# A change to a kernel

A Trainium2 kernel in raw Bass. Each change is traced through the code before it is run; then its result is given, and at the end why.

## The inputs

From the reference program:

~~~python
kernel_name = 'mk_prb_d1_jaxref_r4_4aa810'
~~~

The reference program's inputs, by name, type and shape:

~~~text
L0_attn_hidden_states: float32 [4, 1024, 512]
L0_attn_Wq: float32 [512, 2048]
L0_attn_bq: float32 [2048]
L0_attn_Wcmp: float32 [512, 1]
L0_attn_bcmp: float32 [1]
L0_attn_Wk: float32 [512, 128]
L0_attn_bk: float32 [128]
L0_attn_Wv: float32 [512, 128]
L0_attn_bv: float32 [128]
L0_attn_Wlk: float32 [512, 2048]
L0_attn_blk: float32 [2048]
L0_attn_Wlv: float32 [512, 2048]
L0_attn_blv: float32 [2048]
L0_attn_qn_w: float32 [128]
L0_attn_kn_w: float32 [128]
L0_attn_Wo: float32 [2048, 512]
L0_attn_bo: float32 [512]
L0_ffn_input2: float32 [512, 512]
L0_ffn_scale: float32 []
L0_ffn_scale1: float32 []
~~~

## The kernel

This version passes the check below. Parts that the changes do not touch are left out, as marked.

~~~python
from contextlib import ExitStack
import concourse.bass as bass
from concourse import mybir
F32 = mybir.dt.float32
F32R = mybir.dt.float32r
BF16 = mybir.dt.bfloat16
F8 = mybir.dt.float8e4
ALU = mybir.AluOpType
ACT = mybir.ActivationFunctionType
NB, SEQ, HID, NH, D = 4, 1024, 512, 16, 128
NT = SEQ // 128
KT = HID // 128
# ... lines 13 to 18 stand in the diff
RMS_EPS = 128 * 1e-6
SQD = float(D) ** 0.5
XR, QR = 4, 2
C_ID, C_MK, C_MG, C_SEL, C_M32, C_N = 0, 128, 512, 640, 672, 704
AHEAD = 9
FIRST_TILES = 7
FIRST, LAST = -AHEAD, NU + 6
SIGNALS = (
# ... lines 27 to 35 stand in the diff
def units_of(u):
    return [u] if u % 8 == 0 else [u - 1, u] if u % 2 == 0 else [u, u - 1]
def width(u):
    return 32 * (u % 8 + 1)
def nloc(u):
    return 128 if u % 8 == 0 else 256
# ... lines 42 to 47 left out
def tile_base(t):
    return t - AHEAD if t < 8 else 14 + 6 * (t - 8) if t < 16 else 64 * (t // 8 - 1) + 9 + 7 * (t % 8)
LAGS = {"stats": (0, 0, 0), "power": (0, 0, 0), "norm": (1, 1, 1), "turn": (2, 2, 3), "hi": (2, 2, 3), "lo": (2, 2, 3),
        "max": (2, 2, 3), "ew": (3, 3, 4), "wm": (3, 3, 4), "et": (3, 4, 8), "park": (3, 3, 4)}
BLOCK_LAGS = {"kv": (4, 5, 7), "put": (4, 5, 7), "rope": (5, 5, 7), "turn": (6, 7, 9), "hi": (6, 7, 9), "lo": (6, 7, 9)}
def tile_at(s, stage):
    for t in range(NTT):
        early = 2 if stage == "et" and t >= 8 and t % 8 == 7 else 0
        if tile_base(t) + LAGS[stage][min(t // 4, 2)] - early == s:
            return t
    return None
def block_at(s, stage):
    for k in range(NTT // 4):
        late = 2 if k >= 2 and k % 2 == 0 else 0
        if tile_base(4 * k + 3) + BLOCK_LAGS[stage][min(k, 2)] + late == s:
# ... lines 63 to 70 stand in the diff
def ffn_at(s, lag):
    for t in range(NTT):
        if ffn_base(t) + lag == s:
            return t
    return None
def weight_chunks():
    out = [("w", 0, c, c - AHEAD) for c in range(6)]
# ... lines 78 to 84 left out
CHUNKS = weight_chunks()
# ... lines 86 to 93 left out
def build(nc, x, Wq, bq, Wcmp, bcmp, Wk, bk, Wv, bv, Wlk, blk, Wlv, blv, qnw, knw, Wo, bo,
# ... lines 95 to 100 left out
    with ctx:
        S = {name: ctx.enter_context(nc.semaphore("s_" + name)) for name in SIGNALS}
        xh = sb("xh", [128, NT, KT, 128], F32R)
        xl = sb("xl", [128, NT, KT, 128], F32R)
        xsh = sb("xsh", [128, KT, 128], F32R)
        xsl = sb("xsl", [128, KT, 128], F32R)
        ini = sb("ini", [128, 2, 512])
        wr = sb("wr", [128, 2, 512])
        wh = sb("wh", [128, 2, KT, 768], F32R)
        wl = sb("wl", [128, 2, KT, 768], F32R)
        woh = sb("woh", [128, 2, 512], F32R)
        wol = sb("wol", [128, 2, 512], F32R)
        acc = sb("acc", [128, NT, 512])
# ... lines 114 to 119 left out
        tA = sb("tA", [128, 2, NT, 64])
        tB = sb("tB", [128, 2, NT, 64])
        cA = sb("cA", [128, 2, 64])
        cB = sb("cB", [128, 2, 64])
        wqk = sb("wqk", [128, 64])
        P = sb("P", [128, 2, 2, 512])
# ... lines 126 to 140 left out
        a8 = sb("a8", [128, 4, 512], F8)
        b8 = sb("b8", [128, 4, 512], F8)
# ... lines 143 to 145 left out
        w2q = sb("w2q", [128, KT, 512], BF16)
        et = sb("et", [128, KT, 128])
        wkv = sb("wkv", [128, KT, 256])
# ... lines 149 to 151 left out
        wcb = sb("wcb", [128, 512])
        bob = sb("bob", [128, 512])
        br = sb("br", [128, 2, 2, 2, 128])
        cst = sb("cst", [128, C_N])
        minus1 = sb("minus1", [128, 128])
        junk = sb("junk", [128, 128], BF16)
# ... lines 158 to 165 stand in the diff
        eg = sb("eg", [128, 2, 128])
        wm = sb("wm", [128, 32])
        sm = sb("sm", [128, 16])
        smt = sb("smt", [128, 2, 12])
        st = sb("st", [128, 2, 12])
        mh = sb("mh", [128, 4])
# ... lines 172 to 179 left out
        isc = sb("isc", [128, 5])
        bcm = sb("bcm", [128, 1])
        wrow = P[:, 1, 0, 0:256]
# ... lines 183 to 185 left out
        bS2 = ctx.enter_context(nc.psum_tensor("bS", [128, 2, 512], F32))
# ... lines 187 to 195 left out
            return ap.bitcast(F32)
        def rows(t):
            return acc[:, t, :] if t < 8 else ini[:, t % 2, :]
        def rows_loaded(e, t):
            if t < 8:
                e.wait_ge(S["d_a%d" % t], 16)
# ... lines 202 to 208 stand in the diff
            p = 2 - u % 2
            return w[:, :, 0:p + 1:p, :]
        def logits_of(t):
            return (bY if t >= FIRST_TILES else bS[1])[:, 0:128]
        def out_of(u):
            return bQK if u == NU - 1 else bY
# ... lines 215 to 230 left out
        def weights_there(e, gi, parts):
            if gi < NG:
                e.wait_ge(S["split"], w_index(gi, parts[-1]) + 1)
            else:
                e.wait_ge(S["d_%s%d" % ("q" if parts[0] == 0 else "v", gi % 2)], 32 * len(parts) * (gi // 2 - 3))
        def wo_there(e, gi):
            if gi < NG:
                e.wait_ge(S["wolo"], o_index(gi, 1) + 1)
            else:
                e.wait_ge(S["d_h"], 64 * (gi - NG + 1))
        def run_sync(e):
            def load_chunk(q):
                kind, gi, c, _ = CHUNKS[q]
# ... lines 244 to 251 left out
                if kind == "o":
# ... lines 253 to 267 left out
            def keep_wo(gi, c):
                e.wait_ge(S["wolo"], o_index(gi, c) + 1)
                e.dma_start(kepto[gi, c, 0], f32(woh[:, c, :])).then_inc(S["d_ko"], 16)
                e.dma_start(kepto[gi, c, 1], f32(wol[:, c, :])).then_inc(S["d_ko"], 16)
            def fetch_w(gi, c):
# ... lines 273 to 277 left out
                landed = S["d_%s%d" % ("q" if c < 4 else "v", gi % 2)]
                for n, half in enumerate(w_halves(gi, c)):
                    e.dma_start(f32(half), kept_of(gi % NG, c, n)).then_inc(landed, 16)
            def fetch_wo(gi):
                e.wait_ge(S["wo"], 8 * gi)
                e.wait_ge(S["d_ko"], 16 * 4 * NG)
                for c in range(2):
                    e.dma_start(f32(woh[:, c, :]), kepto[gi % NG, c, 0]).then_inc(S["d_h"], 16)
                    e.dma_start(f32(wol[:, c, :]), kepto[gi % NG, c, 1]).then_inc(S["d_h"], 16)
            def load_bias(gi):
                g = gi % NG
                if gi >= 2:
                    e.wait_ge(S["raw"], 8 * (gi - 1))
                for j, w in enumerate((bq, blk)):
                    for h in range(2):
                        o = g * 256 + h * 128
                        src = w[o:o + 128].rearrange("(a d) -> a d", a=1).broadcast_to([128, 128])
# ... lines 295 to 314 stand in the diff
                e.wait_ge(S["init"], ffn_pos(t) + 1)
                e.dma_start(inis[t], ini[:, t % 2, :]).then_inc(S["d_is"], 16)
            def park_x(t):
                e.wait_ge(S["lo_x"], t + 1)
                e.dma_start(xs[t, 0], pair(f32(xsh[:, :, :]))).then_inc(S["d_xs"], 16)
                e.dma_start(xs[t, 1], pair(f32(xsl[:, :, :]))).then_inc(S["d_xs"], 16)
            def fetch_x(t):
                u = t // 8 * 64 - 8 + t % 8
                e.wait_ge(S["qk"], u + 1)
                e.wait_ge(S["v"], u + 1)
                e.wait_ge(S["d_xs"], 32 * (t - 7))
                e.dma_start(pair(f32(xh[:, t % 8])), xs[t, 0]).then_inc(S["d_r%d" % (t % 8)], 16)
                e.dma_start(pair(f32(xl[:, t % 8])), xs[t, 1]).then_inc(S["d_r%d" % (t % 8)], 16)
            def store(u):
# ... lines 329 to 337 stand in the diff
                for n, w in enumerate((a8, b8)):
# ... lines 339 to 359 stand in the diff
            load_acc(2)
            load_chunk(0)
            load_chunk(1)
            load_acc(3)
            load_acc(4)
            e.dma_start(wkv[:, :, 0:128], Wk.rearrange("(k p) n -> p k n", p=128)).then_inc(S["d_kv"], 16)
            e.dma_start(wkv[:, :, 128:256], Wv.rearrange("(k p) n -> p k n", p=128)).then_inc(S["d_kv"], 16)
            e.dma_start(bkv[:, 0:128], bk.rearrange("(a n) -> a n", a=1)).then_inc(S["d_kv"], 16)
            e.dma_start(bkv[:, 128:256], bv.rearrange("(a n) -> a n", a=1)).then_inc(S["d_kv"], 16)
# ... lines 369 to 373 left out
            e.dma_start(wrow[:, 0:128], bc(qnw, 128)).then_inc(S["d_t"], 16)
            e.dma_start(wrow[:, 128:256], bc(knw, 128)).then_inc(S["d_t"], 16)
            e.dma_start(tA[:, 1], tabs[0]).then_inc(S["d_t"], 16)
            e.dma_start(tB[:, 1], tabs[1]).then_inc(S["d_t"], 16)
            e.dma_start(cA[:, :, :], ctabs[0]).then_inc(S["d_t"], 16)
            e.dma_start(cB[:, :, :], ctabs[1]).then_inc(S["d_t"], 16)
            load_chunk(4)
            load_chunk(5)
            load_bias(0)
            e.dma_start(bob[:, :], bc(bo, 512)).then_inc(S["d_3"], 16)
            e.dma_start(blT[:, :], blv.rearrange("(h d) -> d h", d=128),
                        allow_slow_non_contiguous=True).then_inc(S["d_3"], 16)
            qnext = 6
# ... lines 387 to 394 stand in the diff
                    park_x(tile_at(s, "park"))
                if u6 is not None and (u6 // 8) % 8 == 7 and s < NU:
                    store(u6)
                if u8 is not None and (u8 // 8) % 8 == 7 and u8 + 8 < NU:
                    load_acc(u8 // 64 * 8 + 8 + u8 % 8)
# ... lines 400 to 404 left out
                for kind, gi, c, split_at in CHUNKS:
                    if kind == "w" and max(split_at, 0) + 2 == s:
                        keep(gi, c)
                    if kind == "o" and split_at + 2 == s:
                        keep_wo(gi, c)
                if s >= 56 and s % 8 < 6 and s // 8 + 1 < NU // 8:
                    fetch_w(s // 8 + 1, s % 8)
                if s % 8 == 6 and 0 < s // 8 + 1 < NU // 8:
                    load_bias(s // 8 + 1)
# ... lines 414 to 426 stand in the diff
                    load_ini(t)
            for u in range(NU - 7, NU):
# ... lines 429 to 435 stand in the diff
                if u < 8:
                    e.wait_ge(S["lo_x"], u + 1)
                elif u // 8 % NG == 0:
                    e.wait_ge(S["d_r%d" % (u % 8)], 32 * (u // 64))
            def proj_qk(u, half):
# ... lines 441 to 447 left out
                for kt in (0, 1) if half == 0 else (2, 3):
                    a, al = xh[:, i, kt, :], xl[:, i, kt, :]
                    b, bl = wh[:, w, kt, 0:512], wl[:, w, kt, 0:512]
                    e.matmul(bQK[:, :], a, b, start=kt == 0, stop=False)
                    e.matmul(bQK[:, :], a, bl, start=False, stop=False)
                    last = e.matmul(bQK[:, :], al, b, start=False, stop=kt == 3)
                if half == 1:
                    last.then_inc(S["qk"], 1)
            def proj_v(u):
# ... lines 457 to 462 left out
                for kt in range(KT):
                    a, al = xh[:, i, kt, :], xl[:, i, kt, :]
                    b, bl = wh[:, w, kt, 512:768], wl[:, w, kt, 512:768]
                    e.matmul(bVC[:, 0:256], a, b, start=kt == 0, stop=False)
                    e.matmul(bVC[:, 0:256], a, bl, start=False, stop=False)
                    last = e.matmul(bVC[:, 0:256], al, b, start=False, stop=kt == KT - 1)
# ... lines 469 to 477 left out
            def scores(u, h):
                b, i, C = u // 64, u % 8, width(u)
                if h == 0:
                    e.wait_ge(S["lo_qk"], u + 1)
                    if u == 0:
                        e.wait_ge(S["eg"], FIRST_TILES)
                    if b == 0 and i % 4 == 0:
                        e.wait_ge(S["lo_ck"], i // 4 + 1)
# ... lines 486 to 496 left out
            def turn_p(u):
                nb = u % 8 // 4 + 1
                for h in range(2):
# ... lines 500 to 509 left out
                    for n in range(nb):
# ... lines 511 to 535 left out
            def out_proj(u, h):
# ... lines 537 to 549 left out
                if h == 1:
                    last.then_inc(S["wo"], 1)
                    free["Y"] = ("acc", u + 1)
            def turn_x(t):
                e.wait_ge(S["xn"], t + 1)
                if free["T"]:
                    e.wait_ge(S[free["T"][0]], free["T"][1])
                for kt in range(KT):
                    last = e.transpose(bT[:, kt * 128:(kt + 1) * 128], xt[:, t % XR, kt * 128:(kt + 1) * 128], ident)
                last.then_inc(S["xt"], 1)
                free["T"] = ("lo_x", t + 1)
            def logits(t):
                e.wait_ge(S["dg"], t + 1)
                if t >= FIRST_TILES:
                    e.wait_ge(S[free["Y"][0]], free["Y"][1])
                    free["Y"] = ("eg", t + 1)
                elif t:
                    e.wait_ge(S["eg"], t)
                e.matmul(logits_of(t), minus1[:, :], dg[:, :], start=True, stop=True).then_inc(S["bc"], 1)
            def entries(t):
                e.wait_ge(S["wm"], t + 1)
# ... lines 571 to 573 left out
                for kt in range(KT):
                    last = e.matmul(entries_of(t)[:, kt * 32:(kt + 1) * 32], xt[:, t % XR, kt * 128:(kt + 1) * 128], wm[:, :],
                                    start=True, stop=True)
                last.then_inc(S["et"], 1)
                free[bank] = ("put_et", t + 1)
            def entries_ffn(t, f):
                e.wait_ge(S["wm"], t + 1)
                e.wait_ge(S[free["T"][0]], free["T"][1])
                e.wait_ge(S["q8"], 4 + ffn_pos(f) + 1)
                e.wait_ge(S[free["Y"][0]], free["Y"][1])
                for kt in range(KT):
                    c = slice(kt * 128, (kt + 1) * 128)
                    m = e.matmul(entries_of(t)[:, kt * 32:(kt + 1) * 32], xt[:, t % XR, c], wm[:, :], start=True, stop=True)
                    if kt == KT - 1:
                        m.then_inc(S["et"], 1)
                    last = e.matmul(bY[:, :], q8[:, ffn_pos(f) % QR, c], w2q[:, kt, :], start=kt == 0, stop=kt == KT - 1)
                last.then_inc(S["ff"], 1)
                free["T"] = ("put_et", t + 1)
                free["Y"] = ("init", ffn_pos(f) + 1)
            def ckv(k):
                e.wait_ge(S["put_et"], 4 * k + 4)
                e.wait_ge(S[free["Y"][0]], free["Y"][1])
                if k == 0:
                    e.wait_ge(S["d_kv"], 16 * 4)
                    e.wait_ge(S["nb"], 1)
                for kt in range(KT):
                    e.matmul(bY[:, 0:256], et[:, kt, :], wkv[:, kt, :], start=kt == 0, stop=False)
                e.matmul(bY[:, 0:256], minus1[0:1, :], bkv[:, :], start=False, stop=True).then_inc(S["kv"], 1)
                free["Y"] = ("lo_cv", k + 1)
            def turn_ck(k):
                e.wait_ge(S["cks"], k + 1)
                e.wait_ge(S[free["T"][0]], free["T"][1])
                e.transpose(bT[:, 0:128], ckr[:, 0:128], ident).then_inc(S["ct"], 1)
                free["T"] = ("lo_ck", k + 1)
            def ffn(t):
                e.wait_ge(S["q8"], 4 + ffn_pos(t) + 1)
                e.wait_ge(S[free["Y"][0]], free["Y"][1])
                for kt in range(KT):
                    last = e.matmul(bY[:, :], q8[:, ffn_pos(t) % QR, kt * 128:(kt + 1) * 128], w2q[:, kt, :],
                                    start=kt == 0, stop=kt == KT - 1)
                last.then_inc(S["ff"], 1)
                free["Y"] = ("init", ffn_pos(t) + 1)
            e.wait_ge(S["d_c"], 16)
            for s in range(FIRST, 0):
# ... lines 618 to 620 left out
                if tile_at(s, "et") is not None:
                    entries(tile_at(s, "et"))
                if block_at(s, "kv") is not None:
                    ckv(block_at(s, "kv"))
            for s in range(NU):
# ... lines 626 to 628 left out
                if block_at(s, "turn") is not None:
                    turn_ck(block_at(s, "turn"))
# ... lines 631 to 635 left out
                if block_at(s, "kv") is not None:
                    ckv(block_at(s, "kv"))
                if tile_at(s, "et") is not None and ffn_at(s, 3) is not None:
                    entries_ffn(tile_at(s, "et"), ffn_at(s, 3))
                elif tile_at(s, "et") is not None:
                    entries(tile_at(s, "et"))
                elif ffn_at(s, 3) is not None:
                    ffn(ffn_at(s, 3))
# ... lines 644 to 687 left out
        def run_scalar(e):
# ... lines 689 to 701 left out
            def hi_p(u):
                nb = u % 8 // 4 + 1
# ... lines 704 to 706 left out
                e.activation(flat(pch[:, 0:nb]), bP[1][:, 0:nb * 256], ACT.Copy).then_inc(S["hi_p"], 1)
# ... lines 708 to 744 left out
            def hi_c(u):
# ... lines 746 to 748 left out
                if u == 0:
                    e.wait_ge(S["bl"], 1)
# ... lines 751 to 754 left out
            def hi_wo(q):
                gi, c = CHUNKS[q][1:3]
                e.wait_ge(S["d_w%d" % (q % 2)], 16 * LANDED[q])
                if gi >= 1:
                    e.wait_ge(S["wo"], 8 * gi)
                    e.wait_ge(S["d_ko"], 64 * gi)
                e.activation(woh[:, c, :], wr[:, q % 2, :], ACT.Copy).then_inc(S["wohi"], 1)
            def hi_x(t):
                e.wait_ge(S["xt"], t + 1)
                if t >= 9:
                    e.wait_ge(S["d_xs"], 32 * (t - 8))
# ... lines 766 to 775 stand in the diff
                e.activation(b8[:, slot8(t), :], bT[:, :], ACT.Copy, scale=isc[:, 2:3],
                             saturate=False).then_inc(S["b8"], 1)
            def cast_w2(kt):
                e.wait_ge(S["d_u%d" % (kt % 3)], 16 * (kt // 3 + 1))
# ... lines 780 to 786 stand in the diff
                e.wait_ge(S["wl"], t + 1)
                if t == 0:
                    e.wait_ge(S["d_c"], 16)
                if t >= 1:
                    e.wait_ge(S["bc"], t)
                e.activation(dg[:, :], ident, ACT.Copy, scale=smt[:, t % 2, 2:3]).then_inc(S["dg"], 1)
            def exp_w(t):
                e.wait_ge(S["eg"], t + 1)
                if t >= 2:
                    e.wait_ge(S["wm"], t - 1)
                e.activation(eg[:, t % 2, :], eg[:, t % 2, :], ACT.Exp, scale=-1.0, bias=smt[:, t % 2, 3:4], accum_out=smt[:, t % 2, 4:5])
                e.activation(smt[:, t % 2, 5:6], smt[:, t % 2, 2:3], ACT.Exp, bias=smt[:, t % 2, 3:4]).then_inc(S["ew"], 1)
            def put_et(t):
                e.wait_ge(S["et"], t + 1)
                if t >= 4:
                    e.wait_ge(S["kv"], t // 4)
                e.activation(et[:, :, (t % 4) * 32:(t % 4 + 1) * 32], entries_of(t).rearrange("p (k c) -> p k c", k=KT),
# ... lines 804 to 815 left out
            def hi_ck(k):
# ... lines 817 to 820 left out
                c = slice((k % 2) * 128, (k % 2 + 1) * 128)
                if b == 0:
                    dst = qkh[:, :, 3 + k % 2, :]
                    src = bT[:, 0:128].unsqueeze(1).broadcast_to([128, 2, 128])
# ... lines 825 to 827 left out
            e.dma_start(wcb[:, :], Wcmp.rearrange("n a -> a n").broadcast_to([128, 512])).then_inc(S["d_g"], 16)
            e.dma_start(bcm[:, :], bc(bcmp, 1)).then_inc(S["d_g"], 16)
            e.dma_start(isc[:, 0:1], bc(sc0, 1)).then_inc(S["d_s"], 16)
            e.dma_start(isc[:, 1:2], bc(sc1, 1)).then_inc(S["d_s"], 16)
            e.wait_ge(S["ones"], 1)
            e.activation(junk[:, 0:1], mh[:, 0:1], ACT.Exp)
            for s in range(FIRST, 0):
                if tile_at(s, "ew") is not None:
                    exp_w(tile_at(s, "ew"))
                if tile_at(s, "hi") is not None:
                    hi_x(tile_at(s, "hi"))
                    cast_x(tile_at(s, "hi"))
                if tile_at(s, "norm") is not None:
                    diagonal(tile_at(s, "norm"))
                if tile_at(s, "et") is not None:
                    put_et(tile_at(s, "et"))
                if block_at(s, "put") is not None:
                    put_kv(block_at(s, "put"))
            for s in range(NU):
# ... lines 847 to 849 left out
                if block_at(s, "hi") is not None:
                    hi_ck(block_at(s, "hi"))
                if tile_at(s, "hi") is not None:
                    hi_x(tile_at(s, "hi"))
                    cast_x(tile_at(s, "hi"))
                if block_at(s, "put") is not None:
                    put_kv(block_at(s, "put"))
                if tile_at(s, "et") is not None:
                    put_et(tile_at(s, "et"))
# ... lines 859 to 884 left out
                if s in W2_STEPS:
                    cast_w2(W2_STEPS.index(s))
# ... lines 887 to 911 left out
        def run_vector(e):
# ... lines 913 to 935 left out
            def neg_r(u):
                e.wait_ge(S["r4"], u + 1)
                e.tensor_scalar(ngr[:, u % 4], r4[:, u % 4, 0:4:2], -1.0, None, ALU.mult,
                                ALU.bypass).then_inc(S["ngr"], 1)
            def mask_cmp(u):
                d_ = bS2[:, :, 256 + width(u) - 32:256 + width(u)]
                e.wait_ge(S["s"], 2 * u + 2)
                e.tensor_tensor(d_, d_, cst[:, C_M32:C_M32 + 32].unsqueeze(1).broadcast_to([128, 2, 32]),
# ... lines 944 to 953 left out
            def neg_max(u):
# ... lines 955 to 960 left out
                else:
                    e.wait_ge(S["r4"], u + 1)
                    by, first, r = -1.0, ALU.mult, r4[:, u % 4, 0:4:2]
                e.scalar_tensor_tensor(out=nm[:, u % 4], in0=m, scalar=by, in1=r.unsqueeze(2).broadcast_to([128, 2, 2]),
                                       op0=first, op1=ALU.mult).then_inc(S["nm"], 1)
# ... lines 966 to 977 left out
            def sums(u):
                e.wait_ge(S["s8"], u + 1)
                e.wait_ge(S["el"], 2 * u + 2)
                e.tensor_scalar(rs[:, u % 4], su[:, u % 4], 1e-9, None, ALU.max, ALU.bypass).then_inc(S["rs0"], 1)
            def inverse(u):
                e.wait_ge(S["s8"], u + 1)
                e.wait_ge(S["el"], 2 * u + 2)
                if u % 8 == 0:
                    e.wait_ge(S["rs0"], u // 8 + 1)
# ... lines 987 to 994 left out
            def add_out(u):
                a = acc[:, u % 8, :]
                e.wait_ge(S["wo"], u + 1)
                if (u // 8) % 8 != 0:
                    e.wait_ge(S["acc"], u - 7)
                elif u < 64:
                    e.wait_ge(S["xn"], u + 1)
                else:
                    e.wait_ge(S["bo"], u // 64 * 8 + u % 8 - 7)
                e.tensor_tensor(a, out_of(u)[:, :], a, ALU.add).then_inc(S["acc"], 1)
# ... lines 1005 to 1008 left out
            def norm_stats(t):
                rows_loaded(e, t)
                if t >= 2:
                    e.wait_ge(S["xn"], t - 1)
                e.bn_stats(st[:, t % 2, 0:6], rows(t)).then_inc(S["bs"], 1)
                e.wait_ge(S["bs"], t + 1)
                e.bn_aggr(st[:, t % 2, 6:8], st[:, t % 2, 0:6]).then_inc(S["ba"], 1)
                e.wait_ge(S["ba"], t + 1)
                e.tensor_scalar(st[:, t % 2, 8:9], st[:, t % 2, 7:8], 1e-5, None, ALU.add, ALU.bypass).then_inc(S["xv"], 1)
            def normalise(t):
                xs = xt[:, t % XR, :]
# ... lines 1020 to 1026 stand in the diff
                if t >= 2:
                    e.wait_ge(S["ew"], t - 1)
                e.tensor_tensor_reduce(junkd[:, :], xs, wcb[:, :], 1.0, bcm[:, 0:1], ALU.mult, ALU.add,
                                       smt[:, t % 2, 2:3]).then_inc(S["wl"], 1)
            def lo_x(t):
                hi, lo = (xh[:, t], xl[:, t]) if t < 8 else (xsh[:, :, :], xsl[:, :, :])
                e.wait_ge(S["b8"], t + 1)
                if t >= 9:
                    e.wait_ge(S["d_xs"], 32 * (t - 8))
                e.tensor_tensor(pair(lo), bT[:, :], f32(pair(hi)), ALU.subtract).then_inc(S["lo_x"], 1)
            def group_max(t):
                e.wait_ge(S["bc"], t + 1)
                if t >= 2:
                    e.wait_ge(S["ew"], t - 1)
                e.tensor_tensor_reduce(eg[:, t % 2, :], logits_of(t), cst[:, C_MG:C_MG + 128], 1.0, -GONE, ALU.add, ALU.min,
                                       smt[:, t % 2, 3:4]).then_inc(S["eg"], 1)
            def excess(n):
                if n < KT:
                    e.wait_ge(S["c8"], n + 1)
# ... lines 1046 to 1056 stand in the diff
                e.tensor_scalar(qb[:, :], b, 120.0, -120.0, ALU.min, ALU.max).then_inc(S["qb"], 1)
                e.wait_ge(S["qb"], n + 1)
                e.tensor_tensor(qb[:, :], b, qb[:, :], ALU.subtract).then_inc(S["qd"], 1)
            def rejoin(n):
                dst = w2q[:, n, :] if n < KT else q8[:, (n - KT) % QR, :]
                e.wait_ge(S["qd"], n + 1)
                if n >= KT + QR:
                    e.wait_ge(S["ff"], n - KT - QR + 1)
                e.scalar_tensor_tensor(out=dst, in0=qb[:, :], scalar=2.0, in1=qa[:, :], op0=ALU.mult,
                                       op1=ALU.add).then_inc(S["qs"], 1)
            def weights4(t):
                e.wait_ge(S["ew"], t + 1)
                e.reciprocal(smt[:, t % 2, 10:11], smt[:, t % 2, 4:5]).then_inc(S["re"], 1)
                e.wait_ge(S["re"], t + 1)
                if t >= 1:
                    e.wait_ge(S["et"], t)
                e.tensor_scalar(wm[:, :], cst[:, C_SEL:C_SEL + 32], smt[:, t % 2, 10:11], smt[:, t % 2, 5:6], ALU.mult,
                                ALU.mult).then_inc(S["wm"], 1)
# ... lines 1075 to 1081 stand in the diff
                e.scalar_tensor_tensor(out=a, in0=bY[:, :], scalar=isc[:, 4:5], in1=a, op0=ALU.mult,
                                       op1=ALU.add).then_inc(S["init"], 1)
            def lo_p(u):
                n = (u % 8 // 4 + 1) * 256
                e.wait_ge(S["hi_p"], u + 1)
                nb = u % 8 // 4 + 1
                e.tensor_tensor(flat(pcl[:, 0:nb]), bP[1][:, 0:n], f32(flat(pch[:, 0:nb])),
                                ALU.subtract).then_inc(S["lo_p"], 1)
            def lo_cv(k):
                b = k // 2
                e.wait_ge(S["css"], k + 1)
                e.tensor_tensor(cvl[:, b % 2, k % 2, :], bY[:, 128:256], f32(cvh[:, b % 2, k % 2, :]),
                                ALU.subtract).then_inc(S["lo_cv"], 1)
            def rope_ck(k):
# ... lines 1096 to 1102 stand in the diff
                e.tensor_tensor(ckr[:, 64:128], ckr[:, 64:128], wqk[:, :], ALU.mult).then_inc(S["crest"], 1)
                e.wait_ge(S["cm"], k + 1)
                e.tensor_tensor(ckr[:, 0:64], ct[:, 0, :], ct[:, 1, :], ALU.add).then_inc(S["cadd"], 1)
                e.wait_ge(S["ckp"], k + 1)
                e.wait_ge(S["cadd"], k + 1)
                e.wait_ge(S["crest"], k + 1)
                e.tensor_scalar(ckr[:, 0:128], ckr[:, 0:128], sm[:, 14:15], None, ALU.mult,
                                ALU.bypass).then_inc(S["cks"], 1)
            def lo_ck(k):
                e.wait_ge(S["hi_ck"], k + 1)
                if k < 2:
                    lo, hi = qkl[:, :, 3 + k, :], qkh[:, :, 3 + k, :]
                    src = bT[:, 0:128].unsqueeze(1).broadcast_to([128, 2, 128])
                else:
                    c = slice((k % 2) * 128, (k % 2 + 1) * 128)
                    lo, hi, src = ckl[:, c], ckh[:, c], bT[:, 0:128]
                e.tensor_tensor(lo, src, f32(hi), ALU.subtract).then_inc(S["lo_ck"], 1)
            for s in range(FIRST, 0):
                if tile_at(s, "stats") is not None:
                    norm_stats(tile_at(s, "stats"))
                if s == FIRST + 1:
                    e.wait_ge(S["d_s"], 16 * 2)
                    e.tensor_scalar(isc[:, 2:4], isc[:, 0:2], 0.5, None, ALU.mult, ALU.bypass)
                    e.reciprocal(sm[:, 14:16], isc[:, 0:2]).then_inc(S["rsc"], 1)
                    e.wait_ge(S["rsc"], 1)
                    e.tensor_tensor(isc[:, 4:5], sm[:, 14:15], sm[:, 15:16], ALU.mult).then_inc(S["isc"], 1)
                if s == FIRST + 1:
                    e.wait_ge(S["d_g"], 16 * 2)
                if s == FIRST + 2:
                    e.wait_ge(S["d_c"], 16)
# ... lines 1133 to 1138 stand in the diff
                    normalise(tile_at(s, "norm"))
                if tile_at(s, "max") is not None:
                    group_max(tile_at(s, "max"))
# ... lines 1142 to 1149 stand in the diff
                    lo_ck(block_at(s, "lo"))
                if u2 is not None:
                    mask_max(u2, 0)
                    mask_cmp(u2)
                    max8(u2, 0)
                    mask_max(u2, 1)
# ... lines 1156 to 1162 left out
                if ffn_at(s, 3) is not None:
                    init(ffn_at(s, 3))
                if block_at(s, "put") is not None:
                    lo_cv(block_at(s, "put"))
# ... lines 1167 to 1194 left out
                if tile_at(s, "wm") is not None:
                    weights4(tile_at(s, "wm"))
                if block_at(s, "rope") is not None:
                    rope_ck(block_at(s, "rope"))
# ... lines 1199 to 1204 left out
                if ffn_at(s, 0) is not None:
                    excess(KT + ffn_pos(ffn_at(s, 0)))
                if ffn_at(s, 1) is not None:
                    rejoin(KT + ffn_pos(ffn_at(s, 1)))
                if s - 1 in W2_STEPS:
                    excess(W2_STEPS.index(s - 1))
                    rejoin(W2_STEPS.index(s - 1))
                if s == 0:
                    e.wait_ge(S["d_3"], 32)
                    e.tensor_scalar(blT[:, :], blT[:, :], 0.5, None, ALU.mult, ALU.bypass).then_inc(S["bl"], 1)
# ... lines 1215 to 1242 left out
        def run_gpsimd(e):
# ... lines 1244 to 1253 left out
            def power_ck(k):
                e.wait_ge(S["cke"], k + 1)
                e.tensor_tensor(sm[:, 14:15], sm[:, 13:14], mh[:, 0:1], ALU.pow).then_inc(S["ckp"], 1)
            def rope_rest(u):
                kr = raw[:, u % 2, :, 1, 64:128]
                e.wait_ge(S["sq"], u + 1)
                e.tensor_tensor(kr, kr, wqk[:, :].unsqueeze(1).broadcast_to([128, 2, 64]),
                                ALU.mult).then_inc(S["krest"], 1)
# ... lines 1262 to 1268 left out
            def normalise_p(u, h):
# ... lines 1270 to 1276 left out
                    e.wait_ge(S["rs"], u + 1)
                    e.wait_ge(S["sub"], u + 1)
                e.tensor_scalar(pl, pl, rs[:, u % 4, h, 1:2], 0.5, ALU.mult, ALU.mult)
                e.tensor_scalar(pc, pc, rs[:, u % 4, h, 0:1], 0.5, ALU.mult, ALU.mult).then_inc(S["norm"], 1)
            def rope_b(u):
                e.wait_ge(S["raw"], u + 1)
# ... lines 1283 to 1289 stand in the diff
                                           tB[:, :, u % 8, d_].unsqueeze(1).broadcast_to([128, 2, 2, 32]), ALU.mult)
                last.then_inc(S["t2"], 1)
                e.tensor_tensor(t1[:, :, :, :], raw[:, u % 2, :, :, 0:64],
                                tA[:, :, u % 8, :].unsqueeze(1).broadcast_to([128, 2, 2, 64]), ALU.mult).then_inc(S["t1"], 1)
            def split(q):
                _, gi, c, _ = CHUNKS[q]
# ... lines 1296 to 1302 left out
                e.tensor_scalar(h_, src, 1.0, 1.0, ALU.mult, ALU.mult).then_inc(S["sh"], 1)
                e.wait_ge(S["sh"], w_index(gi, c) + 1)
                e.tensor_tensor(l_, src, f32(h_), ALU.subtract).then_inc(S["split"], 1)
            def add_bo(t):
                a = acc[:, t % 8, :]
                if t < 8:
                    e.wait_ge(S["acc"], 56 + t + 1)
                    e.wait_ge(S["d_3"], 32)
                else:
                    e.wait_ge(S["d_a%d" % (t % 8)], 16 * (t // 8 + 1))
                e.tensor_tensor(a, a, bob[:, :], ALU.add).then_inc(S["bo0" if t < 8 else "bo"], 1)
            def quant_nan(n):
                dst = w2q[:, n, :] if n < KT else q8[:, (n - KT) % QR, :]
# ... lines 1316 to 1318 left out
                e.tensor_scalar(qn[:, :], dst, BIG / 450.0, 0.0, ALU.mult, ALU.mult).then_inc(S["qn"], 1)
                e.wait_ge(S["qn"], n + 1)
                e.tensor_tensor(dst, dst, qn[:, :], ALU.add).then_inc(S["q8"], 1)
            def new_ck(b, n):
                e.wait_ge(S["lo_ck"], 2 * b + n + 1)
                e.wait_ge(S["s"], 2 * (64 * b - 1) + 2)
                for dst, src in ((qkh, ckh), (qkl, ckl)):
# ... lines 1326 to 1351 stand in the diff
            e.wait_ge(S["ones"], 1)
            for s in range(FIRST, LAST):
                u0, u2 = unit_at(s, 0), unit_at(s, 2)
                if u2 is not None and u2 % 64 == 63 and u2 + 1 < NU:
                    new_ck(u2 // 64 + 1, 0)
                if u0 is not None:
# ... lines 1358 to 1361 left out
                if ffn_at(s, 2) is not None:
                    quant_nan(KT + ffn_pos(ffn_at(s, 2)))
                if s - 2 in W2_STEPS:
                    quant_nan(W2_STEPS.index(s - 2))
                if block_at(s, "rope") is not None:
                    power_ck(block_at(s, "rope"))
                if s < 0 and tile_at(s, "power") is not None:
                    power_x(tile_at(s, "power"))
                if s < 0:
# ... lines 1371 to 1376 stand in the diff
                    power_qk(u0)
                if u2 is not None:
                    keep_8(u2)
                    normalise_p(u2, 0)
                    normalise_p(u2, 1)
                if s >= 0 and tile_at(s, "power") is not None:
# ... lines 1383 to 1389 left out
                if s >= 64 and s // 64 < NB and 3 <= s % 64 < 11:
# ... lines 1391 to 1428 left out
def kernel(**inputs):
# ... lines 1430 to 1438 left out
    for name, v in given.items():
# ... lines 1440 to 1442 left out
        args.append(nc.dram_tensor("in_" + name, a.shape, mybir.dt.from_np(a.dtype), kind="ExternalInput").ap())
    out = nc.dram_tensor("out_0", (NB, SEQ, HID), F32, kind="ExternalOutput").ap()
# ... lines 1445 to 1447 left out
~~~

## The check

Each version is built for the chip and then run in the instruction-level simulator with its race detector on. The run must end, and the outputs must be finite and agree with the reference within bounds. A version can fail by a data race, a semaphore race, a deadlock, NaN or inf, wrong values, a read of memory that it has not written, or a refusal by the build. The simulator fills memory that was never written with NaN and refuses most reads of bytes that still belong to an earlier tile.

## Change 1, to the kernel above

~~~diff
--- before.py
+++ after.py
@@ -13,6 +13,7 @@
 NG = NH // 2
 NU = NB * NG * NT
 NTT = NB * NT
+NL = 16
 NEG = -1e30
 GONE = -3e38
 BIG = 3.4e38
@@ -27,9 +28,9 @@
     "tr qk v s ptl ptc c wo xt bc et kv ct ff "
     "kscale hi_qk pl hi_p lo_p lo_cv sq el es put_v hi_c wohi hi_x b8 ew put_et css hi_ck c8 "
     "lo_qk rs raw t1 krest add ngr mc m8 ttr mr nm lo_c acc wolo bs ba xv xn wl dg lo_x "
-    "eg re wm init nb cke cm crest cadd cks lo_ck bl rsc isc wk tab rs0 "
+    "eg re wm init nb cke cm crest cadd cks lo_ck bl rsc isc wk tab ctab rs0 "
     "r4 rstd ckp norm t2 sh split bo bo0 ones newck e8 s8 sub sqs qb qd qs qn q8 "
-    "d_c d_s d_g d_3 d_t d_kv d_w0 d_w1 d_k0 d_k1 d_ko d_q0 d_q1 d_v0 d_v1 d_h d_f d_e0 d_e1 d_e2 d_e3 d_80 d_81 d_82 d_b0 d_b1 d_xs d_i0 d_i1 d_is d_u0 d_u1 d_u2 "
+    "d_c d_s d_g d_3 d_t d_kv d_w0 d_w1 d_k0 d_k1 d_ko d_q0 d_q1 d_v0 d_v1 d_h d_f0 d_f1 d_e0 d_e1 d_e2 d_e3 d_80 d_81 d_82 d_b0 d_b1 d_xs d_i0 d_i1 d_is d_u0 d_u1 d_u2 "
     "d_r0 d_r1 d_r2 d_r3 d_r4 d_r5 d_r6 d_r7 "
     "d_a0 d_a1 d_a2 d_a3 d_a4 d_a5 d_a6 d_a7 d_o0 d_o1 d_o2 d_o3 d_o4 d_o5 d_o6 d_o7"
 ).split()
@@ -63,8 +64,8 @@
             return k
     return None
 def ffn_base(t):
-    return 64 * (NB - 1) + 6 + 7 * t if t < 8 else tile_base(t) + 5
-W2_STEPS = (5, 8, 10, 13)
+    return 64 * (NB - 1) + 2 + 7 * t // 2 if t < NL else tile_base(t) + 5
+W2_STEPS = (66, 68, 70, 72)
 FFN_ORDER = sorted(range(NTT), key=ffn_base)
 def ffn_pos(t):
     return FFN_ORDER.index(t)
@@ -158,8 +159,8 @@
         xs = nc.dram_tensor("xs", (NTT, 2, 128, 512), F32, kind="Internal").ap()
         kept = nc.dram_tensor("kept", (NG, 6, 2, 128, 512), F32, kind="Internal").ap()
         kepto = nc.dram_tensor("kepto", (NG, 2, 2, 128, 512), F32, kind="Internal").ap()
-        part = nc.dram_tensor("part", (NT, 128, 512), F32, kind="Internal").ap()
-        eights = nc.dram_tensor("eights", (NT, 2, 128, 512), F8, kind="Internal").ap()
+        part = nc.dram_tensor("part", (NL, 128, 512), F32, kind="Internal").ap()
+        eights = nc.dram_tensor("eights", (NL, 2, 128, 512), F8, kind="Internal").ap()
         inis = nc.dram_tensor("inis", (NTT, 128, 512), F32, kind="Internal").ap()
         junkd = sb("junkd", [128, 512], BF16)
         dg = sb("dg", [128, 128])
@@ -202,7 +203,7 @@
             else:
                 e.wait_ge(S["d_i%d" % (t % 2)], 16 * ((t - 8) // 2 + 1))
         def slot8(t):
-            return t % 4 if t < 8 else 3
+            return t % 4 if t < NL else 3
         def bc(ap, n):
             return ap.rearrange("(a n) -> a n", a=1).broadcast_to([128, n])
         def qk_of(w, u):
@@ -295,20 +296,23 @@
                         e.dma_start(br[:, gi % 2, h, j, :], src).then_inc(S["d_b%d" % (gi % 2)], 16)
             def load_acc(t):
                 i = t % 8
-                if t < 8:
-                    e.dma_start(acc[:, i, :], x[0, i * 128:(i + 1) * 128, :]).then_inc(S["d_a%d" % i], 16)
+                if t >= 8:
+                    e.wait_ge(S["d_o%d" % i], 16 * (t // 8))
+                if t < NL:
+                    e.dma_start(acc[:, i, :], x[t // 8, i * 128:(i + 1) * 128, :]).then_inc(S["d_a%d" % i], 16)
                     return
-                e.wait_ge(S["d_is"], 16 * (t - 7))
-                e.wait_ge(S["d_o%d" % i], 16 * (t // 8))
+                e.wait_ge(S["d_is"], 16 * (t - NL + 1))
                 e.dma_start(acc[:, i, :], inis[t]).then_inc(S["d_a%d" % i], 16)
             def load_w2(kt):
-                e.wait_ge(S["et"], kt % 3 + 6)
+                e.wait_ge(S["et"], kt % 3 + NL - 2)
                 if kt >= 3:
                     e.wait_ge(S["c8"], kt - 2)
                 e.dma_start(xt[:, kt % 3 + 1, :], W2[kt * 128:(kt + 1) * 128, :]).then_inc(S["d_u%d" % (kt % 3)], 16)
             def load_ini(t):
-                if t >= 10:
-                    e.wait_ge(S["d_is"], 16 * (t - 9))
+                if 10 <= t < NL + 2:
+                    e.wait_ge(S["xn"], t - 1)
+                if t >= NL + 2:
+                    e.wait_ge(S["d_is"], 16 * (t - NL - 1))
                 e.dma_start(ini[:, t % 2, :], x[t // 8, (t % 8) * 128:(t % 8 + 1) * 128, :]).then_inc(
                     S["d_i%d" % (t % 2)], 16)
             def park_ini(t):
@@ -329,9 +333,11 @@
                 b, i = u // 64, u % 8
                 if b == 0:
                     e.wait_ge(S["bo0"], i + 1)
-                    e.dma_start(part[i], acc[:, i, :]).then_inc(S["d_o%d" % i], 16)
+                else:
+                    e.wait_ge(S["acc"], u + 1)
+                if b < NL // 8:
+                    e.dma_start(part[8 * b + i], acc[:, i, :]).then_inc(S["d_o%d" % i], 16)
                     return
-                e.wait_ge(S["acc"], u + 1)
                 e.dma_start(out[b, i * 128:(i + 1) * 128, :], acc[:, i, :]).then_inc(S["d_o%d" % i], 16)
             def park_eights(t):
                 e.wait_ge(S["b8"], t + 1)
@@ -339,21 +345,21 @@
                     e.dma_start(eights[t, n], w[:, t % 4, :]).then_inc(S["d_e%d" % (t % 4)], 16)
             def fetch_eights(t):
                 if t < 3:
-                    e.wait_ge(S["d_e%d" % t], 64)
+                    e.wait_ge(S["d_e%d" % t], 8 * NL)
                 else:
                     e.wait_ge(S["qd"], KT + ffn_pos(t - 3) + 1)
                 for n, w in enumerate((a8, b8)):
                     e.dma_start(w[:, t % 3, :], eights[t, n]).then_inc(S["d_8%d" % (t % 3)], 16)
             def fetch_part(t):
-                e.wait_ge(S["d_o%d" % t], 16)
+                e.wait_ge(S["d_o%d" % (t % 8)], 16 * (t // 8 + 1))
                 if t < 2:
-                    e.wait_ge(S["d_is"], 16 * (NTT - 8))
+                    e.wait_ge(S["d_is"], 16 * (NTT - NL - 1 + t))
                 else:
-                    e.wait_ge(S["d_f"], 16 * (t - 1))
+                    e.wait_ge(S["d_f%d" % (t % 2)], 16 * (t // 2))
                 e.dma_start(ini[:, t % 2, :], part[t]).then_inc(S["d_i%d" % (t % 2)], 16)
             def store_whole(t):
                 e.wait_ge(S["init"], ffn_pos(t) + 1)
-                e.dma_start(out[0, t * 128:(t + 1) * 128, :], ini[:, t % 2, :]).then_inc(S["d_f"], 16)
+                e.dma_start(out[t // 8, t % 8 * 128:(t % 8 + 1) * 128, :], ini[:, t % 2, :]).then_inc(S["d_f%d" % (t % 2)], 16)
             load_acc(0)
             load_acc(1)
             e.dma_start(cst[:, :], consts).then_inc(S["d_c"], 16)
@@ -387,8 +393,8 @@
             for s in range(FIRST, LAST):
                 u6, u2 = unit_at(s, 7), unit_at(s, 2)
                 u8 = unit_at(s, 9)
-                if tile_at(s, "hi") is not None and tile_at(s, "hi") < 8:
-                    park_eights(tile_at(s, "hi"))
+                if tile_at(s - 1, "hi") is not None and tile_at(s - 1, "hi") < NL:
+                    park_eights(tile_at(s - 1, "hi"))
                 if 64 <= s < NU and s % 8 == 5:
                     fetch_wo(s // 8)
                 if tile_at(s, "park") is not None and tile_at(s, "park") >= 8:
@@ -414,13 +420,13 @@
                 if s + 2 in W2_STEPS:
                     load_w2(W2_STEPS.index(s + 2))
                 t = ffn_at(s, 5)
-                if t is not None and t >= 8:
+                if t is not None and t >= NL:
                     park_ini(t)
-                if t is not None and t < 8:
+                if t is not None and t < NL:
                     store_whole(t)
-                if ffn_at(s, -2) is not None and ffn_at(s, -2) < 8:
+                if ffn_at(s, -2) is not None and ffn_at(s, -2) < NL:
                     fetch_eights(ffn_at(s, -2))
-                if ffn_at(s, 1) is not None and ffn_at(s, 1) < 8:
+                if ffn_at(s, 1) is not None and ffn_at(s, 1) < NL:
                     fetch_part(ffn_at(s, 1))
                 t = tile_at(s + 1, "stats")
                 if t is not None and t >= 8:
@@ -429,7 +435,8 @@
                 store(u)
             for i in range(NT):
                 e.wait_ge(S["d_o%d" % i], 16 * NB)
-            e.wait_ge(S["d_f"], 16 * NT)
+            for n in range(2):
+                e.wait_ge(S["d_f%d" % n], 8 * NL)
         def run_tensor(e):
             free = {"T": None, "Y": None, "V": None}
             def x_there(u):
@@ -766,10 +773,10 @@
                 dst = xh[:, t] if t < 8 else xsh[:, :, :]
                 e.activation(pair(dst), bT[:, :], ACT.Copy).then_inc(S["hi_x"], 1)
             def cast_x(t):
-                if 4 <= t < 8:
-                    e.wait_ge(S["d_e%d" % (t % 4)], 32)
-                if t >= 8:
-                    e.wait_ge(S["qd"], KT + (ffn_pos(t - 1) + 1 if t > 8 else 0))
+                if 4 <= t < NL:
+                    e.wait_ge(S["d_e%d" % (t % 4)], 32 * (t // 4))
+                if t >= NL:
+                    e.wait_ge(S["qd"], KT + (ffn_pos(t - 1) + 1 if t > NL else 0))
                 if t == 0:
                     e.wait_ge(S["isc"], 1)
                 e.activation(a8[:, slot8(t), :], bT[:, :], ACT.Copy, scale=isc[:, 0:1], saturate=False)
@@ -780,7 +787,7 @@
                 if kt:
                     e.wait_ge(S["qd"], kt)
                 else:
-                    e.wait_ge(S["d_e3"], 64)
+                    e.wait_ge(S["d_e3"], 8 * NL)
                 e.activation(a8[:, 3, :], xt[:, kt % 3 + 1, :], ACT.Copy, scale=isc[:, 1:2], saturate=False)
                 e.activation(b8[:, 3, :], xt[:, kt % 3 + 1, :], ACT.Copy, scale=isc[:, 3:4], saturate=False).then_inc(S["c8"], 1)
             def diagonal(t):
@@ -1020,7 +1027,7 @@
                 e.wait_ge(S["rstd"], t + 1)
                 if t >= XR:
                     e.wait_ge(S["et"], t - XR + 1)
-                if 9 <= t < 12:
+                if NL + 1 <= t < NL + 4:
                     e.wait_ge(S["c8"], KT)
                 e.tensor_scalar(xs, rows(t), st[:, t % 2, 6:7], st[:, t % 2, 9:10], ALU.subtract, ALU.mult).then_inc(S["xn"], 1)
                 e.wait_ge(S["xn"], t + 1)
@@ -1046,11 +1053,11 @@
                     a, b = a8[:, 3, :], b8[:, 3, :]
                 else:
                     t = FFN_ORDER[n - KT]
-                    if t < 8:
+                    if t < NL:
                         e.wait_ge(S["d_8%d" % (t % 3)], 32 * (t // 3 + 1))
                     else:
                         e.wait_ge(S["b8"], t + 1)
-                    a, b = a8[:, t % 3 if t < 8 else 3, :], b8[:, t % 3 if t < 8 else 3, :]
+                    a, b = a8[:, t % 3 if t < NL else 3, :], b8[:, t % 3 if t < NL else 3, :]
                 if n:
                     e.wait_ge(S["qs"], n)
                 e.tensor_scalar(qa[:, :], a, 240.0, -240.0, ALU.min, ALU.max)
@@ -1075,7 +1082,7 @@
             def init(t):
                 a = ini[:, t % 2, :]
                 e.wait_ge(S["ff"], ffn_pos(t) + 1)
-                if t < 8:
+                if t < NL:
                     e.wait_ge(S["d_i%d" % (t % 2)], 16 * (t // 2 + NTT // 2 - 3))
                 else:
                     e.wait_ge(S["xn"], t + 1)
@@ -1096,7 +1103,7 @@
                 e.wait_ge(S["css"], k + 1)
                 e.tensor_scalar(sm[:, 13:14], sm[:, 12:13], RMS_EPS, None, ALU.add, ALU.bypass).then_inc(S["cke"], 1)
                 if k == 0:
-                    e.wait_ge(S["tab"], 1)
+                    e.wait_ge(S["ctab"], 1)
                 e.tensor_tensor(ct[:, 0, :], ckr[:, 0:64], cA[:, k % 2, :], ALU.mult)
                 e.tensor_tensor(ct[:, 1, 0:32], ckr[:, 32:64], cB[:, k % 2, 0:32], ALU.mult)
                 e.tensor_tensor(ct[:, 1, 32:64], ckr[:, 0:32], cB[:, k % 2, 32:64], ALU.mult).then_inc(S["cm"], 1)
@@ -1133,6 +1140,8 @@
                 if s == FIRST + 4:
                     e.wait_ge(S["d_kv"], 16 * 4)
                     e.tensor_scalar(bkv[:, :], bkv[:, :], -1.0, None, ALU.mult, ALU.bypass).then_inc(S["nb"], 1)
+                if block_at(s, "rope") is not None:
+                    rope_ck(block_at(s, "rope"))
                 if tile_at(s, "wm") is not None:
                     weights4(tile_at(s, "wm"))
                 if tile_at(s, "norm") is not None:
@@ -1142,8 +1151,6 @@
                     lo_x(tile_at(s, "lo"))
                 if block_at(s, "put") is not None:
                     lo_cv(block_at(s, "put"))
-                if block_at(s, "rope") is not None:
-                    rope_ck(block_at(s, "rope"))
             for s in range(NU):
                 u0, u1, u2, u3, u4, u5 = (unit_at(s, lag) for lag in range(6))
                 if block_at(s, "lo") is not None:
@@ -1283,7 +1290,7 @@
                 if u >= 1:
                     e.wait_ge(S["add"], u)
                 else:
-                    e.wait_ge(S["tab"], 1)
+                    e.wait_ge(S["tab"], 4)
                 for k in range(2):
                     d_, s_ = slice(32 * k, 32 * k + 32), slice(32 - 32 * k, 64 - 32 * k)
                     last = e.tensor_tensor(t2[:, :, :, d_], raw[:, u % 2, :, :, s_],
@@ -1326,26 +1333,28 @@
                     s_ = f32(src[:, n * 128:(n + 1) * 128]).unsqueeze(1).broadcast_to([128, 2, 128])
                     last = e.tensor_copy(dst[:, :, 3 + n, :], s_)
                 last.then_inc(S["newck"], 1)
+            def tables_ck():
+                e.wait_ge(S["d_t"], 16 * 6)
+                w = wrow[:, 128:256]
+                e.tensor_scalar(w, w, SQD, 1.0, ALU.mult, ALU.mult).then_inc(S["wk"], 1)
+                e.wait_ge(S["wk"], 1)
+                e.tensor_tensor(cA[:, :, :], cA[:, :, :], w[:, 0:64].unsqueeze(1).broadcast_to([128, 2, 64]), ALU.mult)
+                for k in range(2):
+                    d_, s_ = slice(32 * k, 32 * k + 32), slice(32 - 32 * k, 64 - 32 * k)
+                    e.tensor_tensor(cB[:, :, d_], cB[:, :, d_], w[:, s_].unsqueeze(1).broadcast_to([128, 2, 32]),
+                                    ALU.mult)
+                e.tensor_tensor(wqk[:, :], wrow[:, 64:128], wrow[:, 192:256], ALU.mult).then_inc(S["ctab"], 1)
             def tables():
                 b8_ = [128, NT, 64]
-                e.wait_ge(S["d_t"], 16 * 6)
                 for j in range(2):
                     w = wrow[:, j * 128:(j + 1) * 128]
                     if j:
-                        e.tensor_scalar(w, w, SQD, 1.0, ALU.mult, ALU.mult).then_inc(S["wk"], 1)
                         e.wait_ge(S["wk"], 1)
                     e.tensor_tensor(tA[:, j], tA[:, 1], w[:, 0:64].unsqueeze(1).broadcast_to(b8_), ALU.mult)
                     for k in range(2):
                         d_, s_ = slice(32 * k, 32 * k + 32), slice(32 - 32 * k, 64 - 32 * k)
                         e.tensor_tensor(tB[:, j, :, d_], tB[:, 1, :, d_],
-                                        w[:, s_].unsqueeze(1).broadcast_to([128, NT, 32]), ALU.mult)
-                w = wrow[:, 128:256]
-                e.tensor_tensor(cA[:, :, :], cA[:, :, :], w[:, 0:64].unsqueeze(1).broadcast_to([128, 2, 64]), ALU.mult)
-                for k in range(2):
-                    d_, s_ = slice(32 * k, 32 * k + 32), slice(32 - 32 * k, 64 - 32 * k)
-                    e.tensor_tensor(cB[:, :, d_], cB[:, :, d_], w[:, s_].unsqueeze(1).broadcast_to([128, 2, 32]),
-                                    ALU.mult)
-                e.tensor_tensor(wqk[:, :], wrow[:, 64:128], wrow[:, 192:256], ALU.mult).then_inc(S["tab"], 1)
+                                        w[:, s_].unsqueeze(1).broadcast_to([128, NT, 32]), ALU.mult).then_inc(S["tab"], 1)
             e.memset(minus1[:, :], -1.0)
             e.memset(sq[:, :, 128:129], RMS_EPS)
             e.memset(mh[:, :], -0.5).then_inc(S["ones"], 1)
@@ -1371,6 +1380,8 @@
                     for q, c in enumerate(CHUNKS):
                         if c[0] == "w" and c[3] == s:
                             split(q)
+                if s == -3:
+                    tables_ck()
                 if s == -2:
                     tables()
                 if u0 is not None:
~~~

### Trace

1. The hunks in order.
- `NL = 16` added; semaphores `ctab`, `d_f0`, `d_f1` replace `d_f`.
- `ffn_base`: tiles 0..15 deferred to `194 + 7*t//2`; `W2_STEPS` becomes (66, 68, 70, 72).
- DRAM `part` and `eights` grow to 16 entries.
- `slot8`: tiles below 16 use `a8`/`b8` slot `t % 4`.
- `load_acc`: tiles 8..15 load from `x`, after `d_o`.
- `load_w2`, `load_ini`: new counts on `et`, `xn`, `d_is`.
- `store`: batch 1 also goes to `part`.
- `fetch_eights`, `fetch_part`, `store_whole`: new counts on `d_e`, `d_o`, `d_is`, `d_f0/1`.
- Sync loop: `park_eights` one step later, for t < 16; final waits on `d_f0/1`.
- `cast_x`, `cast_w2`, `normalise`, `excess`, `init`: 8 becomes `NL`.
- `rope_ck` waits `ctab` and moves ahead of `weights4` in the prologue.
- `rope_b` waits `tab >= 4`; `tables` is split into `tables_ck` (s = -3) and `tables` (s = -2).

2. Schedule. `tile_base`: tiles 0..7 at -9..-2; 8..15 at 14, 20, ..., 56; 16..23 at 73, 80, ..., 122; 24..31 at 137..186. `ffn_base`: 16..31 at 78..191; 0..15 at 194, 197, 201, 204, ..., 243, 246. All values are distinct. The last `ffn(15)` is at 249 < `NU` = 256 and `store_whole(15)` at 251. `ffn_pos(t)` is t-16 for t ≥ 16 and 16+t below 16.

3. `d_e`. Each `park_eights` adds 32, four tiles per slot, total 128 = `8*NL`.
- `cast_x(4)` waits 32, `cast_x(15)` waits 96. Each is the full count of the previous park in that slot, and the next park needs `b8 >= t+1`, so no later increment can fill it.
- Does the delayed park block? Tile 3 has "hi" at -4 and is parked at -3; `cast_x(7)` comes at 0. Tile 0 is parked at -6; `cast_x(4)` is at -3. Tile 15 is parked at 60.
- `cast_w2(0)` at 66 waits `d_e3 >= 128`, after park 15.

4. `load_w2` into `xt` slots 1..3. kt = 0 waits `et >= 14`: tile 13, slot 1. kt = 1 waits for tile 14, slot 2; kt = 2 for tile 15, slot 3. Tile 15 "et" is at 56+8-2 = 62, and the loads are issued at 64, 66, 68, 70. kt = 3 waits `c8 >= 1`. `normalise(17..19)` rewrites slots 1..3 behind `c8 >= 4`; tile 16 uses slot 0. `cast_x(16)` at 76 waits `qd >= 4`, posted at 73. `cast_x(17)` waits `qd >= 5`, from `excess` at 78.

5. `ini` slots.
- `load_ini(10)` waits `xn >= 9`, which is `normalise(8)`, the last reader of slot 0 after `norm_stats(8)`. `load_ini(17)` waits `xn >= 16`, tile 15.
- `load_ini(18)` waits `d_is >= 16`: `park_ini(16)` issued at 83, load at 86; park 17 is not issued until 90.
- `load_acc(16)` waits `d_is >= 16` at step 129, when parks 16..22 (last at 120) are issued. The Trainium skill, DMA: Bandwidth & Descriptors, warns that a wait on a semaphore shared by DMAs in flight can be filled by a later one. The sync queue has already passed `d_is >= 16` at 86 with only park 16 issued, which orders it.
- `load_acc(23)` at 136 waits 128; park 23 was issued at 127, park 24 comes at 147. `load_acc(31)` at 200 waits 256, the total.

6. `fetch_part`. t = 0 at 195 waits `d_is >= 240`; park 30 was issued at 189, park 31 at 196, so 240 is the full issued count and slot 0 is free. t = 1 at 198 waits 256. t = 2 at 202 waits `d_f0 >= 16`, `store_whole(0)` at 199. t = 3 at 205 needs store 1 at 202. t = 15 at 247 waits `d_f1 >= 112`, store 13 at 244. The `d_o` wait for t = 8 is 32; the third increment comes from `store` of batch 2 near 191, yet `load_acc(16)` already passed `d_o0 >= 32` on the same queue at 129. `init(0)` waits `d_i0 >= 208`: twelve `load_ini` plus one fetch, 13 × 16. `init(15)` waits 16 × 20 on `d_i1`: 12 + 8 loads. Final `d_f` waits are 128 each, eight stores each.

7. `fetch_eights`. t = 0 at 192 waits `d_e0 >= 128`. t = 3 waits `qd >= 4+16+1`, the `excess` of tile 0, at 194; the fetch is at 202. `excess` waits `d_8 >= 32*(t//3+1)`: t = 15 needs 192 on `d_80`, six fetches. Slots 0..2 are no longer written by `cast_x` after tile 14.

8. `acc` for batch 1. `load_acc(8..15)` reads `x[1]` after `d_o >= 16`; `add_bo` adds the bias behind `d_a >= 32`. `store` sends it to `part[8+i]` after `acc >= u+1`; `init` adds the feed-forward term once. Each `d_o` still reaches 64.

9. Moved `rope_ck`. Block 0: base -6, "put" at -2, "rope" at -1, so `lo_cv(0)` still precedes it. `css` comes from `put_kv(0)` at -2. `ctab` comes from GpSimd at -3, which needs only `d_t`. `ckp` comes from `power_ck(0)` at -1 on GpSimd, after `tables`, needing only `cke`. Block 1 "rope" is at 3. No cycle appears. `ctab` sits on the last instruction only, the `wqk` write; the earlier `cA`/`cB` writes are on the same partitions and so on the same Q7 cores, in queue order.

10. `tables`. Trip j = 0 reads `tA[:, 1]`, `tB[:, 1]` and `wrow[:, 0:128]`, covered by `d_t >= 96` earlier on that queue. Trip j = 1 waits `wk >= 1` and overwrites `tA[:, 1]` in place after the j = 0 reads, a write after read in unchanged issue order, though `wk` is now posted ahead of those reads. `tab` reaches 4 after four `tB` writes. Does `rope_b(0)` see `tA`? The `tA[:, 1]` write carries no increment but precedes the two `tB` writes that bring `tab` to 4; the Trainium skill, GPSIMD Engine Reference, says each core starts its share of the next instruction after finishing its share of the previous one, and every core stays on its own partitions. `rope_rest` reads `wqk` on GpSimd with no `ctab` wait, but `tab >= 4` in `rope_b(0)` counts later instructions; the call order of the two is left out.

11. `wrow` aliases `P[:, 1, 0, 0:256]`. Its last reader is now the fourth `tB` write instead of the `wqk` write; both are covered by `tab >= 4` ahead of unit 0. The writers of `P` are left out. Any other waiter on `tab` is also left out.

12. Weighing. Every printed count matches, the waits point to earlier steps, and SBUF and PSUM do not grow. The riskiest new access is `fetch_part(0)` overwriting `ini[:, 0]`, closed by `e.wait_ge(S["d_is"], 16 * (NTT - NL - 1 + t))` issued before park 31. Remaining doubt lies in the shared-count waits on `d_is` and `d_o` and the unprinted users of the tables. The forecast is a pass.

Verdict before the run: it passes the check (chance of passing: 70 in 100).

### Result

The version passed the check.

## Why change 1 passed

A near version failed with a semaphore race:

~~~text
SemaphoreRace: SP (I-1414) waits for semaphore $209 s_d_f >= 16, which can be met by SP (I-1390) (incremented it to 16) and also by SP (I-1408) (incremented it to 32): on hardware the wait may pass after either.
~~~

From that version to this one:

~~~diff
--- before.py
+++ after.py
@@ -22,5 +22,5 @@
 XR, QR = 4, 2
 C_ID, C_MK, C_MG, C_SEL, C_M32, C_N = 0, 128, 512, 640, 672, 704
-AHEAD = 8
+AHEAD = 9
 FIRST_TILES = 7
 FIRST, LAST = -AHEAD, NU + 6
@@ -31,5 +31,5 @@
     "eg re wm init nb cke cm crest cadd cks lo_ck bl rsc isc wk tab ctab rs0 "
     "r4 rstd ckp norm t2 sh split bo bo0 ones newck e8 s8 sub sqs qb qd qs qn q8 "
-    "d_c d_s d_g d_3 d_t d_kv d_w0 d_w1 d_k0 d_k1 d_ko d_q0 d_q1 d_v0 d_v1 d_h d_f d_e0 d_e1 d_e2 d_e3 d_80 d_81 d_82 d_b0 d_b1 d_xs d_i0 d_i1 d_is d_u0 d_u1 d_u2 "
+    "d_c d_s d_g d_3 d_t d_kv d_w0 d_w1 d_k0 d_k1 d_ko d_q0 d_q1 d_v0 d_v1 d_h d_f0 d_f1 d_e0 d_e1 d_e2 d_e3 d_80 d_81 d_82 d_b0 d_b1 d_xs d_i0 d_i1 d_is d_u0 d_u1 d_u2 "
     "d_r0 d_r1 d_r2 d_r3 d_r4 d_r5 d_r6 d_r7 "
     "d_a0 d_a1 d_a2 d_a3 d_a4 d_a5 d_a6 d_a7 d_o0 d_o1 d_o2 d_o3 d_o4 d_o5 d_o6 d_o7"
@@ -356,9 +356,9 @@
                     e.wait_ge(S["d_is"], 16 * (NTT - NL - 1 + t))
                 else:
-                    e.wait_ge(S["d_f"], 16 * (t - 1))
+                    e.wait_ge(S["d_f%d" % (t % 2)], 16 * (t // 2))
                 e.dma_start(ini[:, t % 2, :], part[t]).then_inc(S["d_i%d" % (t % 2)], 16)
             def store_whole(t):
                 e.wait_ge(S["init"], ffn_pos(t) + 1)
-                e.dma_start(out[t // 8, t % 8 * 128:(t % 8 + 1) * 128, :], ini[:, t % 2, :]).then_inc(S["d_f"], 16)
+                e.dma_start(out[t // 8, t % 8 * 128:(t % 8 + 1) * 128, :], ini[:, t % 2, :]).then_inc(S["d_f%d" % (t % 2)], 16)
             load_acc(0)
             load_acc(1)
@@ -436,5 +436,6 @@
             for i in range(NT):
                 e.wait_ge(S["d_o%d" % i], 16 * NB)
-            e.wait_ge(S["d_f"], 16 * NL)
+            for n in range(2):
+                e.wait_ge(S["d_f%d" % n], 8 * NL)
         def run_tensor(e):
             free = {"T": None, "Y": None, "V": None}
~~~

The most fragile place is the reuse of `ini[:, t % 2]` under the denser schedule `7 * t // 2`. `store_whole(0)` is issued at step 199. `store_whole(1)` is issued at 202, ahead of `fetch_part(2)` in the same step.

With one `d_f`, both stores can be in flight when `fetch_part(2)` waits for 16. That matches the message: I-1414 can be met by I-1390 or I-1408. Only `store_whole` increments `d_f`, so the counts 16 and 32 belong to stores 0 and 1. The other line that differs, `AHEAD = 9`, does not enter `ffn_base` below `NL`, so it moves none of these steps.

The rule is stated in the Trainium skill, DMA: Bandwidth & Descriptors, and the message agrees with it: use one semaphore per in-flight slot, since a later DMA's increments can fill the count. The line `e.wait_ge(S["d_f%d" % (t % 2)], 16 * (t // 2))` keeps the change right. Only `store_whole(t - 2)` can meet it, because the next store on that semaphore, `store_whole(t)`, is issued after this wait on the same queue.

The kernel before the change also shared `d_f`. There `fetch_part(1)` (206) followed store 0 (203) on the queue, and store 1 (210) waited on it through `init`, which likely ordered their increments. Now `fetch_part(1)` (198) precedes store 0.

The trace in hindsight. Step 6 decided it by matching the `d_f0`/`d_f1` counts. It did not note that store 1 is issued before `fetch_part(2)` at 202, the reason the split is needed, and step 12 ranked the `d_is` wait as riskier.

Step 5 has two false numbers. "last at 120": park 22 is at 115 + 5 + 5 = 125. "park 23 was issued at 127": it is at 132, still before `load_acc(23)` at 136, so the closure stands.

The step numbers for `load_acc` and `store` in steps 5 and 6 rest on the unprinted `unit_at`; steps 10 and 11 rest on left-out lines. The run settles the `d_is`, `d_o` and table doubts for the simulator only.

To carry over. When a change packs a DMA schedule closer, list for each wait on a DMA semaphore every DMA already issued on it, including those earlier in the same step. If the wait counts only some of them, and an uncounted one's increments are not ordered after the counted ones, give each buffer slot its own semaphore.
